# A change to a kernel

A Trainium2 kernel in raw Bass for eight cores. Each change is traced through the code before it is run; then its result is given, and at the end why.

## The inputs

From the reference program:

~~~python
kernel_name = 'mk_macaron_d1_jaxref_2048_daf3ff'
def setup_inputs(seed: int = 0):
    np.random.seed(seed)
    _w = jnp.asarray
    def _L0_attn_setup():
        import jax, jax.numpy as jnp
        import numpy as np
        HIDDEN = 2048
        NUM_HEADS = 16
        HEAD_DIM = 128
        BLOCK_SIZE = 64
        NUM_ACTIVE_BLOCKS = 4
        NEG_INF = -1e+30
        def _block_diagonal_additive_mask(seq_len: int) -> jnp.ndarray:
            bandwidth = NUM_ACTIVE_BLOCKS // 2
            bid = jnp.arange(seq_len) // BLOCK_SIZE
            active = jnp.abs(bid[:, None] - bid[None, :]) <= bandwidth
            return jnp.where(active, 0.0, NEG_INF).astype(jnp.float32)
        key = jax.random.key(seed)
        k0, k1, k2, k3, k4 = jax.random.split(key, 5)
        B, S = (2, 2048)
        scale = 1.0 / np.sqrt(HIDDEN)
        return {'hidden_states': jax.random.normal(k0, (B, S, HIDDEN), dtype=jnp.float32), 'Wq': jax.random.normal(k1, (HIDDEN, NUM_HEADS * HEAD_DIM), dtype=jnp.float32) * scale, 'Wk': jax.random.normal(k2, (HIDDEN, NUM_HEADS * HEAD_DIM), dtype=jnp.float32) * scale, 'Wv': jax.random.normal(k3, (HIDDEN, NUM_HEADS * HEAD_DIM), dtype=jnp.float32) * scale, 'Wo': jax.random.normal(k4, (NUM_HEADS * HEAD_DIM, HIDDEN), dtype=jnp.float32) * scale}
    _L0_attn_in = _L0_attn_setup()
    def _L0_ffn_setup():
        import jax, jax.numpy as jnp
        import numpy as np
        B, S, D, K, R = (4, 2048, 2048, 8, 64)
        key = jax.random.key(seed)
        ks = jax.random.split(key, 7)
        x = jax.random.normal(ks[0], (B, S, D), dtype=jnp.float32)
        U = jax.random.normal(ks[1], (K, D, R), dtype=jnp.float32) * 0.02
        V = jax.random.normal(ks[2], (K, R, D), dtype=jnp.float32) * 0.02
        W1 = jax.random.normal(ks[3], (D, D), dtype=jnp.float32) * 0.02
        b1 = jnp.zeros((D,), dtype=jnp.float32)
        W2 = jax.random.normal(ks[4], (D, K), dtype=jnp.float32) * 0.02
        b2 = jnp.zeros((K,), dtype=jnp.float32)
        return {'x': x, 'U': U, 'V': V, 'W1': W1, 'b1': b1, 'W2': W2, 'b2': b2}
    _L0_ffn_in = _L0_ffn_setup()
    _d = {
        "L0_attn_hidden_states": _L0_attn_in["hidden_states"],
        "L0_attn_Wq": _L0_attn_in["Wq"],
        "L0_attn_Wk": _L0_attn_in["Wk"],
        "L0_attn_Wv": _L0_attn_in["Wv"],
        "L0_attn_Wo": _L0_attn_in["Wo"],
        "L0_ffn_U": _L0_ffn_in["U"],
        "L0_ffn_V": _L0_ffn_in["V"],
        "L0_ffn_W1": _L0_ffn_in["W1"],
        "L0_ffn_b1": _L0_ffn_in["b1"],
        "L0_ffn_W2": _L0_ffn_in["W2"],
        "L0_ffn_b2": _L0_ffn_in["b2"],
    }
    _x0 = _d["L0_attn_hidden_states"]
    _d["L0_attn_hidden_states"] = jax.random.normal(jax.random.fold_in(jax.random.key(seed), 1), (4, 4096, 2048), dtype=_x0.dtype)
    del _x0
    return _d
~~~

## The kernel

This version passes the check below. Parts that the changes do not touch are left out, as marked.

~~~python
from collections import deque
from contextlib import ExitStack
import numpy as np
import ml_dtypes
import concourse.bass as bass
import concourse.mybir as mybir
from concourse.bass_utils import run_bass_kernel_spmd
F32 = mybir.dt.float32
BF16 = mybir.dt.bfloat16
AF = mybir.ActivationFunctionType
ALU = mybir.AluOpType
AX = mybir.AxisListType
BF = ml_dtypes.bfloat16
D = 2048
NT = 17
NQ = 16
NEG = -1.0e30
EPS = 1e-5
QSCALE = float(128 ** -0.5)
GROUPS = [(0, 3), (3, 2), (5, 3), (8, 3), (11, 3), (14, 3)]
QGROUPS = [(0, 3), (3, 2), (5, 3), (8, 3), (11, 3), (14, 2)]
NG = 6
GROUP_OF = {t: g for g, (a, n) in enumerate(GROUPS) for t in range(a, a + n)}
PAIRS = 8
class Signal:
    def __init__(self, h, name, known):
        self.h, self.name, self.n, self.at, self.known = h, name, 0, {}, known
    def mark(self, key, by=1):
        self.n += by
        self.at[key] = self.n
        return self.h, by
    def of(self, key):
        if self.known is None:
            return 1
        return self.known[self.name][key]
class Waiter:
    def __init__(self, e):
        self.e, self.seen = e, {}
    def wait_ge(self, sig, key):
        v = sig.of(key)
        if self.seen.get(sig.name, 0) < v:
            self.seen[sig.name] = v
            self.e.wait_ge(sig.h, v)
    def own(self, sig):
        if self.seen.get(sig.name, 0) < sig.n:
            self.seen[sig.name] = sig.n
            self.e.wait_ge(sig.h, sig.n)
def tiles(L, g):
    a, n = (GROUPS if L == "a" else QGROUPS)[g]
    return range(a, a + n)
def schedule():
    steps = []
    go = steps.append
    bank = {"at": 0, "of": 5, "last": [None] * 5}
    def r(evict):
        i = bank["at"]
        bank["at"] = (i + 1) % bank["of"]
        before, bank["last"][i] = bank["last"][i], evict
        return i, before
# ... lines 60 to 65 left out
    xslot = {}
# ... lines 67 to 69 left out
    def load_x(t, w1=None):
        s, before = xs.popleft()
        xslot[("a", t)] = s
        go(("load_x", t, s, before, w1))
    def ln_stats(k, L, ts, use):
        go(("ln_stats", k, L, tuple(ts), use))
    def ln_apply(k, L, i, t, use):
        n = xn[L]
        xn[L] = n + 1
        go(("ln_apply", k, L, i, t, use, n))
        return n
    def ln_turn(L, n, dst, g, w, i, t, use):
        for half in range(2):
            go(("ln_turn", L, n, half, dst, g, w, i, t, use, tb["n"]))
            tb["n"] += 1
    def w1(L, g, e):
        i, before = r(("act_h", (L, g, e)))
        s = hs[L]
        hs[L] += 1
        go(("w1", L, g, e, i, before))
        logits(L)
        go(("relu", L, g, e, i, s))
        lg_late[L] = (g, e, s)
    def logits(L):
        if lg_late[L] is not None:
            g, e, s = lg_late[L]
            lg_late[L] = None
            go(("logits", L, g, e, s, soft_at[0]))
    def softmax(L, g):
        soft.add((L, g))
        soft_at[0] = (L, g)
        go(("softmax", L, g))
# ... lines 102 to 105 left out
        def z(t, i):
            s = zs[L]
            zs[L] += 1
            go(("z", L, g, t, i, s))
            return s
        def zturn(t, s):
            k = zts[L]
            zts[L] += 1
            go(("zturn", L, g, t, s, tb["n"], k))
            tb["n"] += 1
            return k
# ... lines 117 to 136 left out
    def ln2_do(g, i):
        t = GROUPS[g][0] + i
        n = ln_apply(1, "a", i, t, "ln2")
        xs.append((xslot[("a", t)], t))
        return n
# ... lines 142 to 144 left out
        def begin():
            ln_stats(1, "a", tiles("a", g), "ln2")
            for i in range(min(2, n)):
                kept[i] = ln2_do(g, i)
        def one(i):
            def run():
                ln_turn("a", kept[i], "xn2s", g, n, i, GROUPS[g][0] + i, "ln2")
                if i == n - 1:
                    go(("store_xn2", g))
                if i == 0 and n == 3:
                    kept[2] = ln2_do(g, 2)
            return run
# ... lines 157 to 161 left out
        def begin():
            ln_stats(0, "a", tiles("a", g), "ln1")
            for i in range(min(2, n)):
                kept[i] = ln_apply(0, "a", i, a + i, "ln1")
        def one(i):
            def run():
                ln_turn("a", kept[i], "xnT", g, n, i, a + i, "ln1")
                if i == 0 and n == 3:
                    kept[2] = ln_apply(0, "a", 2, a + 2, "ln1")
            return run
# ... lines 172 to 215 left out
            def more_x(g=g):
                for t in tiles("a", g + 1):
                    if ("a", t) not in xslot:
                        load_x(t)
# ... lines 220 to 241 left out
    events = {}
# ... lines 243 to 247 left out
    def between():
        for f in events.pop(slot[0], []):
            f()
        slot[0] += 1
    def start_unit(k, pr, t):
        u = units[0]
        units[0] += 1
        events.setdefault(k + 4, []).append(lambda: go(("values", u, pr, t)))
        events.setdefault(k + 3, []).append(lambda: go(("turn", u, pr, t)))
        events.setdefault(k, []).append(lambda: go(("scores", u, pr, t)))
    ready_after = [(0, 2), (2, 4), (4, 7), (7, 10), (10, 13), (13, 16)]
    for pr in range(PAIRS):
# ... lines 260 to 284 left out
    loaded = set()
    def load_x1(t):
        s, *before = xc_free.popleft()
        xslot[("c", t)] = s
        loaded.add(t)
        go(("load_x1", t, s, tuple(before)))
    def wo(t, cg):
        i, before = r(("dve_x2", (t, cg)))
        go(("wo", t, cg, i, before))
    def store_x2(t):
        go(("store_x2", t))
        xc_free.append((xslot[("c", t)], "x2", t))
    go(("load_o", 0))
    for t in range(0, 3):
        load_x1(t)
    go(("load_o", 1))
    for t in range(3, 5):
        load_x1(t)
    for cg in range(4):
        for t in range(3):
# ... lines 305 to 343 left out
    def load_x2(t):
        s, *before = xc_free.popleft()
        xslot[("c", t)] = s
        go(("load_x2", t, s, tuple(before)))
# ... lines 348 to 351 left out
        def begin():
            ln_stats(0, "c", tiles("c", g), "ln3")
            for i in range(min(2, n)):
                kept[i] = ln_apply(0, "c", i, a + i, "ln3")
        def one(i):
            def run():
                ln_turn("c", kept[i], "xnT", g, n, i, a + i, "ln3")
                if i == 0 and n == 3:
                    kept[2] = ln_apply(0, "c", 2, a + 2, "ln3")
            return run
# ... lines 362 to 407 left out
def emit(known):
    nc = bass.Bass("TRN2", target_bir_lowering=False)
    steps, xslot, where, tb_first, n_units = schedule()
    dx = nc.dram_tensor("x", [NT * 128, D], F32, kind="ExternalInput")
    dw1 = nc.dram_tensor("w1", [D, D], F32, kind="ExternalInput")
    dwq = nc.dram_tensor("wq", [D, D], F32, kind="ExternalInput")
    dwk = nc.dram_tensor("wk", [D, D], F32, kind="ExternalInput")
    dwv = nc.dram_tensor("wv", [D, D], F32, kind="ExternalInput")
    dwo = nc.dram_tensor("wo", [D, D], F32, kind="ExternalInput")
    dvf = nc.dram_tensor("vflat", [D, 512], F32, kind="ExternalInput")
    duf = nc.dram_tensor("uflat", [512, D], F32, kind="ExternalInput")
    dw2 = nc.dram_tensor("w2p", [128, 128], F32, kind="ExternalInput")
    db1 = nc.dram_tensor("b1t", [128, 16], F32, kind="ExternalInput")
    db2 = nc.dram_tensor("b2b", [128, 8], F32, kind="ExternalInput")
    didb = nc.dram_tensor("d_idb", [128, 128], BF16, kind="ExternalInput")
    dy = nc.dram_tensor("y", [NQ * 128, D], F32, kind="ExternalOutput")
    x1d = nc.dram_tensor("x1d", [NQ * 128, D], F32, kind="Internal")
    x2d = nc.dram_tensor("x2d", [NQ * 128, D], F32, kind="Internal")
    xn2d = nc.dram_tensor("xn2d", [128, 16 * NT * 128], BF16, kind="Internal")
    od = nc.dram_tensor("od", [128, 16 * NQ * 128], BF16, kind="Internal")
    ctx = ExitStack()
    base = (nc.sbuf_base + 31) // 32 * 32
    def at(name, off, cols, dt):
        return nc.alloc_sbuf_tensor_at(name, [128, cols], dt, offset=base + off)
    def psum(name, cols):
        return ctx.enter_context(nc.psum_tensor(name, [128, cols], F32))
    sigs = {}
    def S(name):
        if name not in sigs:
            sigs[name] = Signal(ctx.enter_context(nc.semaphore(name)), name, known)
        return sigs[name]
    def view(t, off, *dims):
        return bass.AP(t, off, [[t.ap().ap[0][0], 128], *[list(d) for d in dims]])
    W1a = [at(f"W1a{s}", 16384 * s, 8192, BF16) for s in range(4)]
# ... lines 442 to 449 left out
    zTa = [at(f"zTa{s}", 205056 + 1024 * s, 512, BF16) for s in range(3)]
    xoff = [0, 12288, 20480, 32768, 45056, 57344]
    xn2T = [at(f"xn2T{g}", xoff[g], 16 * 128 * GROUPS[g][1], BF16) for g in range(NG)]
    Praw = [at(f"Praw{s}", 73728 + 3072 * s, 768, F32) for s in range(2)]
    Pn = [at(f"Pn{s}", 79872 + 1536 * s, 768, BF16) for s in range(2)]
    PTs = [at(f"PTs{s}", 82944 + 1536 * s, 768, BF16) for s in range(2)]
    ost = [at(f"ost{s}", 86016 + 1536 * s, 768, BF16) for s in range(3)]
    slab = [122880, 98304]
    wS = {(n, s): at(f"w{n}S{s}", slab[s] + 8192 * j, 4096, BF16)
          for j, n in enumerate("kqv") for s in range(2)}
    kqv = [147456, 173056]
    Kb = [at(f"Kb{s}", kqv[s], 2 * NT * 128, BF16) for s in range(2)]
    Vb = [at(f"Vb{s}", kqv[s] + 8704, NT * 256, BF16) for s in range(2)]
    Qb = [at(f"Qb{s}", kqv[s] + 17408, 2 * NQ * 128, BF16) for s in range(2)]
    woff = [122880, 0, 16384, 32768]
    Wo = [at(f"Wo{s}", woff[s], 8192, BF16) for s in range(4)]
    Ob = [at(f"Ob{s}", 147456 + 12288 * s, 16 * 384, BF16) for s in range(2)]
# ... lines 467 to 477 left out
    def tiny(name, cols, dt):
        size = cols * (4 if dt == F32 else 2)
        t = at(name, small[0], cols, dt)
        small[0] += (size + 31) // 32 * 32
        return t
# ... lines 483 to 485 left out
    idb = tiny("idb", 128, BF16)
# ... lines 487 to 490 left out
    exb = tiny("exb", 24, F32)
    alb = [tiny(f"alb{s}", 24, F32) for s in range(2)]
    smb = tiny("smb", 12, F32)
    att = [tiny(f"att{s}", 8, F32) for s in range(2)]
    R = [psum(f"R{i}", 512) for i in range(5)]
    pL = psum("pL", 512)
    pS = psum("pS", 1024)
    pT = pS.bitcast(BF16)
    pPT = pL.bitcast(BF16)
    X = {"a": Xa, "c": Xc}
    W1 = {"a": W1a, "c": W1c}
    V = {"a": Va, "c": Vc}
    U = {"a": Ua, "c": Uc}
# ... lines 504 to 508 left out
    def xbuf(L, t):
        return X[L][xslot[(L, t)]]
    def xnt(L, g):
        return xnT[L][g % 2] if L == "a" else xnT[L][where[g]]
    def w_cols(dram, col0, width):
        n = dram.shape[1]
        return bass.AP(dram, col0, [[n, 128], [128 * n, 16], [1, width]])
    def w_rows(dram, row0):
        return bass.AP(dram, row0 * D, [[D, 128], [128 * D, 4], [1, D]])
    def wcol(t, off, width):
        return view(t, off, (512, 16), (1, width))
    def unit(t):
        j0 = 1 if t == 0 else 0
        return j0, j0 * 128, 384 - j0 * 128
    last_unit = {}
    unit_of = {}
    for st in steps:
# ... lines 526 to 529 left out
    for st in steps:
        if st[0] == "v":
            last_v[st[1]][st[2]] = (st[1], st[2], st[3])
    soft_order = {L: [st[2] for st in steps if st[0] == "softmax" and st[1] == L] for L in "ac"}
    ost_of = {}
    for pr in range(PAIRS):
        for g in range(NG):
            ost_of[(pr, g)] = pr * NG + g
    before_c = {0: 4, 1: 5, 2: 0, 3: 1}
    def w1_key(e):
        return ("lo" if e % 4 < 2 else "hi", e // 4)
    def sync(e):
        sp = Waiter(e)
        for st in steps:
            kind = st[0]
            if kind == "load_x":
                _, t, s, before, w1 = st
                if before is not None:
                    sp.wait_ge(S("dve_xn"), ("ln2", before))
                    if before < NQ:
                        sp.wait_ge(S(f"x1_stored{s}"), before)
# ... lines 551 to 569 left out
            elif kind == "load_xn2T":
                _, g, after = st
                a, n = GROUPS[g]
                if after is None:
                    sp.wait_ge(S("pe_v"), last_v["a"][NG - 1])
                    sp.wait_ge(S("pe_w1"), ("a", NG - 1, 15))
                else:
                    sp.wait_ge(S("pe_w1"), ("a", NG - 1, after))
                sp.wait_ge(S(f"xn2_stored{g}"), g)
                e.dma_start(view(xn2T[g], 0, (n * 128, 16), (1, n * 128)),
                            bass.AP(xn2d, a * 128, [[16 * NT * 128, 128], [NT * 128, 16],
                                                    [1, n * 128]])).then_inc(
                    *S(f"xn2T_loaded{g}").mark(g, 16))
            elif kind == "values":
                _, u, pr, t = st
                g = GROUP_OF[t]
                a, n = QGROUPS[g]
                if t == a + n - 1:
                    o = ost_of[(pr, g)] % 3
                    sp.wait_ge(S("dve_o"), u)
                    dst = bass.AP(od, 2 * pr * NQ * 128 + a * 128,
                                  [[16 * NQ * 128, 128], [NQ * 128, 2], [1, n * 128]])
                    e.dma_start(dst, view(ost[o], 0, (n * 128, 2), (1, n * 128))).then_inc(
                        *S(f"o_stored{o}").mark((pr, g), 16))
            elif kind in ("load_x1", "load_x2"):
                _, t, s, before = st
                if before[0] == "proj":
                    sp.wait_ge(S("pe_proj"), before[1:])
                elif before[0] == "attention":
                    sp.wait_ge(S("pe_o"), n_units - 1)
                    for g in (3, 4, 5):
                        sp.wait_ge(S(f"o_stored{ost_of[(PAIRS - 1, g)] % 3}"), (PAIRS - 1, g))
                elif before[0] == "x2":
                    sp.wait_ge(S(f"x2_stored{s}"), before[1])
                else:
                    sp.wait_ge(S(f"y_stored{s}"), before[1])
                src = x1d if kind == "load_x1" else x2d
                if kind == "load_x1":
                    sp.wait_ge(S(f"x1_stored{xslot[('a', t)]}"), t)
                else:
                    sp.wait_ge(S(f"x2_stored{x2_slot[t]}"), t)
                e.dma_start(Xc[s][:, :], src[t * 128:(t + 1) * 128, :]).then_inc(
                    *S(f"xc_loaded{s}").mark((kind, t), 16))
            elif kind == "load_o":
                g = st[1]
                a, n = QGROUPS[g]
                if g < 2:
                    sp.wait_ge(S("pe_o"), last_unit[PAIRS - 2])
                else:
                    sp.wait_ge(S("pe_wo"), (sum(QGROUPS[g - 2]) - 1, 3))
                for pr in range(PAIRS):
                    sp.wait_ge(S(f"o_stored{ost_of[(pr, g)] % 3}"), (pr, g))
                e.dma_start(view(Ob[g % 2], 0, (n * 128, 16), (1, n * 128)),
                            bass.AP(od, a * 128, [[16 * NQ * 128, 128], [NQ * 128, 16],
                                                  [1, n * 128]])).then_inc(
                    *S(f"o_loaded{g % 2}").mark(g, 16))
            elif kind == "store_x2":
                t = st[1]
                s = x2_slot[t]
                sp.wait_ge(S("dve_x2"), (t, 3))
                e.dma_start(x2d[t * 128:(t + 1) * 128, :], Xc[s][:, :]).then_inc(
                    *S(f"x2_stored{s}").mark(t, 16))
            elif kind == "store":
                t = st[2]
                s = xslot[("c", t)]
                sp.wait_ge(S("dve_u"), ("c", t, 3))
                e.dma_start(dy[t * 128:(t + 1) * 128, :], Xc[s][:, :]).then_inc(
                    *S(f"y_stored{s}").mark(t, 16))
        for t in range(NQ):
            sp.wait_ge(S(f"y_stored{xslot[('c', t)]}"), t)
    def gpsimd(e):
        gp = Waiter(e)
        for st in steps:
# ... lines 643 to 656 left out
            elif kind == "slabs":
# ... lines 658 to 666 left out
                for n, src in (("k", dwk), ("q", dwq), ("v", dwv)):
                    e.dma_start(view(wS[(n, s)], 0, (256, 16), (1, 256)),
                                w_cols(src, pr * 256, 256)).then_inc(
                        *S(f"slab_{n}{s}").mark(pr, 16))
            elif kind == "load_wo":
                cg = st[1]
                gp.wait_ge(S("pe_proj"), (PAIRS - 2, 5) if cg == 0 else
                           (PAIRS - 1, {1: 1, 2: 2, 3: 4}[cg]))
                e.dma_start(wcol(Wo[cg], 0, 512), w_cols(dwo, cg * 512, 512)).then_inc(
                    *S(f"wo_loaded{cg}").mark(cg, 16))
            elif kind == "load_w1c":
                s = st[1]
                if s == 0:
                    gp.wait_ge(S("pe_o"), n_units - 1)
                    for g in (3, 4, 5):
                        gp.wait_ge(S(f"o_stored{ost_of[(PAIRS - 1, g)] % 3}"), (PAIRS - 1, g))
                else:
                    gp.wait_ge(S("pe_wo"), (NQ - 1, s - 1))
                e.dma_start(wcol(W1c[s], 0, 512), w_cols(dw1, s * 512, 512)).then_inc(
                    *S(f"w1_loaded_clo{s}").mark(s, 16))
            elif kind == "weights_c":
                gp.wait_ge(S("pe_wo"), (NQ - 1, 3))
                e.dma_start(wcol(Vc, 0, 512), w_cols(dvf, 0, 512)).then_inc(
                    *S("v_loaded_c").mark(0, 16))
                e.dma_start(view(Uc, 0, (D, 4), (1, D)), w_rows(duf, 0)).then_inc(
                    *S("u_loaded_c").mark(0, 16))
    def tensor(e):
        pe = Waiter(e)
        def turn_bank(n):
            if n == tb_first["last"] or n == tb_first["last"] + 1:
                pe.wait_ge(S("act_p"), (n_units - 1, 1))
            elif n >= 2:
                pe.wait_ge(S("act_turned"), ("n", n - 2))
            pe.wait_ge(S("const_idb"), 0)
        for st in steps:
# ... lines 702 to 714 left out
            elif kind == "w1":
# ... lines 716 to 725 left out
                for c in range(16):
                    ins = e.matmul(R[i][:, 0:w],
                                   W1[L][e1 // 4][:, c * 512 + (e1 % 4) * 128:
                                                  c * 512 + (e1 % 4 + 1) * 128],
                                   src[:, c * w:(c + 1) * w], start=(c == 0), stop=(c == 15))
                ins.then_inc(*S("pe_w1").mark((L, g, e1)))
            elif kind == "logits":
                _, L, g, e1, s, softmax_before = st
# ... lines 734 to 736 left out
                pe.wait_ge(S("w2_loaded"), 0)
                if softmax_before is not None:
                    pe.wait_ge(S("dve_logits"), softmax_before)
                if L == "c":
                    pe.wait_ge(S("dve_pt"), n_units - 1)
                second = 1 if L == "a" else 5
                for t in range(n):
                    ins = e.matmul(pL[:, col + t * 8: col + t * 8 + 8],
# ... lines 745 to 747 left out
                                   stop=(e1 == 15), skip_group_check=True)
                ins.then_inc(*S("pe_lg").mark((L, g, e1)))
                S("pe_lg").at[("h", L, s)] = S("pe_lg").n
            elif kind == "v":
# ... lines 752 to 804 left out
            elif kind == "scores":
                _, u, pr, t = st
                s = pr % 2
                j0, c0, w = unit(t)
                pe.wait_ge(S("act_kv"), ("k", pr, GROUP_OF[t + 1], 1))
                pe.wait_ge(S("dve_q"), ("q", pr, GROUP_OF[t], 1))
                if u:
                    pe.wait_ge(S("act_p"), (u - 1, 1))
                else:
                    pe.wait_ge(S("dve_mask"), 3)
                for h in range(2):
                    for half in range(2):
                        lo = max(c0, 64 * half)
                        hi = 320 + 64 * half
                        key = (t - 1) * 128 + lo
                        ins = e.matmul(
                            pS[64 * half:64 * half + 64, h * 512 + lo: h * 512 + hi],
                            Qb[s][:, h * NQ * 128 + t * 128 + 64 * half:
                                  h * NQ * 128 + t * 128 + 64 * half + 64],
                            Kb[s][:, h * NT * 128 + key: h * NT * 128 + key + hi - lo],
                            start=True, stop=True)
                ins.then_inc(*S("pe_s").mark(u))
            elif kind == "turn":
                _, u, pr, t = st
                b = u % 2
                j0, c0, w = unit(t)
                pe.wait_ge(S("dve_pn"), (u, 1))
                if u:
                    pe.wait_ge(S("dve_pt"), u - 1)
                else:
                    pe.wait_ge(S("dve_logits"), ("a", soft_order["a"][-1]))
                for h in range(2):
                    for j in range(j0, 3):
                        o = h * 384 + j * 128
                        ins = e.transpose(pPT[:, o:o + 128], Pn[b][:, o:o + 128], idb[:, :])
                ins.then_inc(*S("pe_pt").mark(u))
            elif kind == "values":
                _, u, pr, t = st
                s = pr % 2
                b = u % 2
                j0, c0, w = unit(t)
                g = GROUP_OF[t + 1]
                pe.wait_ge(S("dve_pt"), u)
                pe.wait_ge(S("dve_o") if u else S("dve_u"), u - 1 if u else o_bank_before)
                pe.wait_ge(S("act_kv"), ("v", pr, g, GROUPS[g][1] - 1))
                for h in range(2):
                    for j in range(j0, 3):
                        o = (t - 1 + j) * 256 + h * 128
                        ins = e.matmul(R[4][:, h * 128:(h + 1) * 128], Vb[s][:, o:o + 128],
                                       PTs[b][:, (h * 3 + j) * 128:(h * 3 + j + 1) * 128],
                                       start=(j == j0), stop=(j == 2))
                ins.then_inc(*S("pe_o").mark(u))
            elif kind == "wo":
                _, t, cg, i, before = st
                g = GROUP_OF[t]
                a, n = QGROUPS[g]
                w = n * 128
                pe.wait_ge(S(f"wo_loaded{cg}"), cg)
                pe.wait_ge(S(f"o_loaded{g % 2}"), g)
                pe.wait_ge(S(before[0]), before[1])
                for h in range(16):
                    ins = e.matmul(R[i][:, :],
                                   Ob[g % 2][:, h * w + (t - a) * 128: h * w + (t - a + 1) * 128],
                                   Wo[cg][:, h * 512:(h + 1) * 512],
                                   start=(h == 0), stop=(h == 15))
                ins.then_inc(*S("pe_wo").mark((t, cg)))
    def vector(e):
        dve = Waiter(e)
        for st in steps:
# ... lines 874 to 914 left out
                def three(t, off=0):
                    return view(t, off, (8, n), (1, 8))
                def wide(off):
                    return view(smb, off, (1, n), (0, 8))
# ... lines 919 to 923 left out
                e.tensor_reduce(m, three(lgb), AX.X, ALU.max).then_inc(*ch.mark("at"))
# ... lines 925 to 928 left out
                e.tensor_reduce(s, three(exb), AX.X, ALU.add).then_inc(*ch.mark("at"))
# ... lines 930 to 951 left out
            elif kind == "mask":
                n = tb_first["attention"] + 5
                dve.wait_ge(S("act_turned"), ("n", n))
                for q in range(4):
                    h, half = q // 2, q % 2
                    lo = h * 512 + (320 if half == 0 else 0)
                    e.memset(pS[64 * half:64 * half + 64, lo:lo + 64], NEG).then_inc(
                        *S("dve_mask").mark(q))
            elif kind == "proj" and st[1] == "q":
                _, pk, pr, g, k, i, before = st
                a, n = QGROUPS[g]
                o = k * NQ * 128 + a * 128
                w = n * 128
                dve.wait_ge(S("pe_proj"), (pk, pr, g, k))
                e.tensor_scalar_mul(Qb[pr % 2][:, o:o + w], R[i][:, 0:w], QSCALE).then_inc(
                    *S("dve_q").mark((pk, pr, g, k)))
            elif kind == "scores":
                _, u, pr, t = st
                b = u % 2
                j0, c0, w = unit(t)
                a = att[b]
                dve.wait_ge(S("pe_s"), u)
                e.reduce_max(a[:, 0:2], view(pS, c0, (512, 2), (1, w)), AX.X, negate=True).then_inc(
                    *S("dve_max").mark(u))
                dve.wait_ge(S("act_p"), (u, 1))
                e.reciprocal(a[:, 4:6], a[:, 2:4]).then_inc(*S("dve_rs").mark(u))
                dve.own(S("dve_rs"))
                if u >= 2:
                    dve.wait_ge(S("pe_pt"), u - 2)
                for h in range(2):
                    e.tensor_scalar_mul(Pn[b][:, h * 384 + c0:(h + 1) * 384],
                                        Praw[b][:, h * 384 + c0:(h + 1) * 384],
                                        a[:, 4 + h:5 + h]).then_inc(*S("dve_pn").mark((u, h)))
            elif kind == "turn":
                _, u, pr, t = st
                b = u % 2
                j0, c0, w = unit(t)
                dve.wait_ge(S("pe_pt"), u)
                if u >= 2:
                    dve.wait_ge(S("pe_o"), u - 2)
                if j0:
                    out, src = (view(x, 128, (384, 2), (1, 256)) for x in (PTs[b], pPT))
                else:
                    out, src = PTs[b][:, :], pPT[:, 0:768]
                e.tensor_copy(out, src).then_inc(*S("dve_pt").mark(u))
            elif kind == "values":
                _, u, pr, t = st
                g = GROUP_OF[t]
                a, n = QGROUPS[g]
                q = ost_of[(pr, g)]
                dve.wait_ge(S("pe_o"), u)
                if q >= 3:
                    dve.wait_ge(S(f"o_stored{q % 3}"), ((q - 3) // NG, (q - 3) % NG))
                e.tensor_copy(view(ost[q % 3], (t - a) * 128, (n * 128, 2), (1, 128)),
                              view(R[4], 0, (128, 2), (1, 128))).then_inc(*S("dve_o").mark(u))
            elif kind == "wo":
                _, t, cg, i, before = st
                s = x2_slot[t]
                xs = Xc[s][:, cg * 512:(cg + 1) * 512]
                dve.wait_ge(S(f"xc_loaded{s}"), ("load_x1", t))
                dve.wait_ge(S("pe_wo"), (t, cg))
                e.tensor_add(xs, xs, R[i][:, :]).then_inc(*S("dve_x2").mark((t, cg)))
    def scalar(e):
        act = Waiter(e)
        for name, dst, src in (("b1", b1T, db1), ("b2", B2b, db2), ("idb", idb, didb)):
            e.dma_start(dst[:, :], src[:, :]).then_inc(*S("const_" + name).mark(0, 16))
        for st in steps:
            kind = st[0]
# ... lines 1020 to 1065 left out
            elif kind == "proj" and st[1] != "q":
# ... lines 1067 to 1070 left out
                if pk == "k":
# ... lines 1072 to 1074 left out
                    else:
                        act.wait_ge(S("xn2_stored5"), 5)
                    o = k * NT * 128 + a * 128
                    e.copy(Kb[pr % 2][:, o:o + w], R[i][:, 0:w]).then_inc(
                        *S("act_kv").mark((pk, pr, g, k)))
                else:
                    t = a + k
                    e.copy(Vb[pr % 2][:, t * 256:(t + 1) * 256], R[i][:, 0:256]).then_inc(
                        *S("act_kv").mark((pk, pr, g, k)))
            elif kind == "scores":
                _, u, pr, t = st
                b = u % 2
                j0, c0, w = unit(t)
                a = att[b]
                act.wait_ge(S("dve_max"), u)
                if u >= 2:
                    act.wait_ge(S("dve_pn"), (u - 2, 1))
                for h in range(2):
                    e.activation(Praw[b][:, h * 384 + c0:(h + 1) * 384],
                                 pS[:, h * 512 + c0: h * 512 + 384], AF.Exp, bias=a[:, h:h + 1],
                                 accum_out=a[:, 2 + h:3 + h]).then_inc(*S("act_p").mark((u, h)))
    x2_slot = {}
    x2_again = set()
    for st in steps:
# ... lines 1099 to 1103 left out
    for st in steps:
# ... lines 1105 to 1114 left out
def build_nc():
    known = emit(None)[1]
    return emit(known)[0]
def _host_inputs(L0_attn_hidden_states, L0_attn_Wq, L0_attn_Wk, L0_attn_Wv,
# ... lines 1119 to 1126 left out
    U = np.asarray(L0_ffn_U, dtype=np.float32)
    V = np.asarray(L0_ffn_V, dtype=np.float32)
# ... lines 1129 to 1136 left out
    idb = np.eye(128, dtype=BF)
# ... lines 1138 to 1141 left out
        b, half = core // 2, core % 2
# ... lines 1143 to 1147 left out
_NC_CACHE = {}
def kernel(**inputs):
    in_maps = _host_inputs(**inputs)
    if "nc" not in _NC_CACHE:
        _NC_CACHE["nc"] = build_nc()
    nc = _NC_CACHE["nc"]
    res = run_bass_kernel_spmd(nc, in_maps, core_ids=list(range(8)))
    y = np.empty((4, 4096, D), dtype=np.float32)
    for core in range(8):
        b, half = core // 2, core % 2
        part = res.results[core]["y"]
        y[b, half * 2048:(half + 1) * 2048] = part if half == 0 else part[::-1]
    return y
~~~

## The check

Each version is built for the chip and then run in the instruction-level simulator with its race detector on. The run must end, and the outputs must be finite and agree with the reference within bounds. A version can fail by a data race, a semaphore race, a deadlock, NaN or inf, wrong values, a read of memory that it has not written, or a refusal by the build. The simulator fills memory that was never written with NaN and refuses most reads of bytes that still belong to an earlier tile.

## Change 1, to the kernel above

~~~diff
--- before.py
+++ after.py
@@ -252,8 +252,8 @@
     def start_unit(k, pr, t):
         u = units[0]
         units[0] += 1
+        events.setdefault(k + 6, []).append(lambda: go(("store_o", u, pr, t)))
         events.setdefault(k + 4, []).append(lambda: go(("values", u, pr, t)))
-        events.setdefault(k + 3, []).append(lambda: go(("turn", u, pr, t)))
         events.setdefault(k, []).append(lambda: go(("scores", u, pr, t)))
     ready_after = [(0, 2), (2, 4), (4, 7), (7, 10), (10, 13), (13, 16)]
     for pr in range(PAIRS):
@@ -294,11 +294,9 @@
     def store_x2(t):
         go(("store_x2", t))
         xc_free.append((xslot[("c", t)], "x2", t))
-    go(("load_o", 0))
-    for t in range(0, 3):
-        load_x1(t)
-    go(("load_o", 1))
-    for t in range(3, 5):
+    for g in (0, 1):
+        go(("load_o", g))
+    for t in range(0, 5):
         load_x1(t)
     for cg in range(4):
         for t in range(3):
@@ -424,7 +422,7 @@
     x1d = nc.dram_tensor("x1d", [NQ * 128, D], F32, kind="Internal")
     x2d = nc.dram_tensor("x2d", [NQ * 128, D], F32, kind="Internal")
     xn2d = nc.dram_tensor("xn2d", [128, 16 * NT * 128], BF16, kind="Internal")
-    od = nc.dram_tensor("od", [128, 16 * NQ * 128], BF16, kind="Internal")
+    od = nc.dram_tensor("od", [NQ * 128, D], BF16, kind="Internal")
     ctx = ExitStack()
     base = (nc.sbuf_base + 31) // 32 * 32
     def at(name, off, cols, dt):
@@ -450,10 +448,9 @@
     zTa = [at(f"zTa{s}", 205056 + 1024 * s, 512, BF16) for s in range(3)]
     xoff = [0, 12288, 20480, 32768, 45056, 57344]
     xn2T = [at(f"xn2T{g}", xoff[g], 16 * 128 * GROUPS[g][1], BF16) for g in range(NG)]
-    Praw = [at(f"Praw{s}", 73728 + 3072 * s, 768, F32) for s in range(2)]
-    Pn = [at(f"Pn{s}", 79872 + 1536 * s, 768, BF16) for s in range(2)]
-    PTs = [at(f"PTs{s}", 82944 + 1536 * s, 768, BF16) for s in range(2)]
-    ost = [at(f"ost{s}", 86016 + 1536 * s, 768, BF16) for s in range(3)]
+    P = [at(f"P{s}", 73728 + 1536 * s, 768, BF16) for s in range(3)]
+    PT = [at(f"PT{s}", 78336 + 1536 * s, 768, BF16) for s in range(3)]
+    ost = [at(f"ost{s}", 82944 + 512 * s, 256, BF16) for s in range(4)]
     slab = [122880, 98304]
     wS = {(n, s): at(f"w{n}S{s}", slab[s] + 8192 * j, 4096, BF16)
           for j, n in enumerate("kqv") for s in range(2)}
@@ -491,12 +488,11 @@
     exb = tiny("exb", 24, F32)
     alb = [tiny(f"alb{s}", 24, F32) for s in range(2)]
     smb = tiny("smb", 12, F32)
-    att = [tiny(f"att{s}", 8, F32) for s in range(2)]
+    att = [tiny(f"att{s}", 8, F32) for s in range(8)]
     R = [psum(f"R{i}", 512) for i in range(5)]
     pL = psum("pL", 512)
     pS = psum("pS", 1024)
     pT = pS.bitcast(BF16)
-    pPT = pL.bitcast(BF16)
     X = {"a": Xa, "c": Xc}
     W1 = {"a": W1a, "c": W1c}
     V = {"a": Va, "c": Vc}
@@ -531,10 +527,9 @@
         if st[0] == "v":
             last_v[st[1]][st[2]] = (st[1], st[2], st[3])
     soft_order = {L: [st[2] for st in steps if st[0] == "softmax" and st[1] == L] for L in "ac"}
-    ost_of = {}
-    for pr in range(PAIRS):
-        for g in range(NG):
-            ost_of[(pr, g)] = pr * NG + g
+    def o_stores(t):
+        u = unit_of[(PAIRS - 1, t)]
+        return [(f"o_stored{v % 4}", v) for v in range(u - 3, u + 1)]
     before_c = {0: 4, 1: 5, 2: 0, 3: 1}
     def w1_key(e):
         return ("lo" if e % 4 < 2 else "hi", e // 4)
@@ -580,25 +575,27 @@
                             bass.AP(xn2d, a * 128, [[16 * NT * 128, 128], [NT * 128, 16],
                                                     [1, n * 128]])).then_inc(
                     *S(f"xn2T_loaded{g}").mark(g, 16))
-            elif kind == "values":
+            elif kind == "scores":
                 _, u, pr, t = st
-                g = GROUP_OF[t]
-                a, n = QGROUPS[g]
-                if t == a + n - 1:
-                    o = ost_of[(pr, g)] % 3
-                    sp.wait_ge(S("dve_o"), u)
-                    dst = bass.AP(od, 2 * pr * NQ * 128 + a * 128,
-                                  [[16 * NQ * 128, 128], [NQ * 128, 2], [1, n * 128]])
-                    e.dma_start(dst, view(ost[o], 0, (n * 128, 2), (1, n * 128))).then_inc(
-                        *S(f"o_stored{o}").mark((pr, g), 16))
+                sp.wait_ge(S("act_p"), (u, 1))
+                if u >= 3:
+                    sp.wait_ge(S("pe_o"), u - 3)
+                e.dma_start_transpose(view(PT[u % 3], 0, (128, 6), (1, 128)),
+                                      P[u % 3][:, :]).then_inc(
+                    *S(f"p_turned{u % 3}").mark(u, 16))
+            elif kind == "store_o":
+                _, u, pr, t = st
+                sp.wait_ge(S("dve_o"), u)
+                e.dma_start(od[t * 128:(t + 1) * 128, pr * 256:(pr + 1) * 256],
+                            ost[u % 4][:, :]).then_inc(*S(f"o_stored{u % 4}").mark(u, 16))
             elif kind in ("load_x1", "load_x2"):
                 _, t, s, before = st
                 if before[0] == "proj":
                     sp.wait_ge(S("pe_proj"), before[1:])
                 elif before[0] == "attention":
                     sp.wait_ge(S("pe_o"), n_units - 1)
-                    for g in (3, 4, 5):
-                        sp.wait_ge(S(f"o_stored{ost_of[(PAIRS - 1, g)] % 3}"), (PAIRS - 1, g))
+                    for name, u in o_stores(NQ - 1):
+                        sp.wait_ge(S(name), u)
                 elif before[0] == "x2":
                     sp.wait_ge(S(f"x2_stored{s}"), before[1])
                 else:
@@ -617,12 +614,13 @@
                     sp.wait_ge(S("pe_o"), last_unit[PAIRS - 2])
                 else:
                     sp.wait_ge(S("pe_wo"), (sum(QGROUPS[g - 2]) - 1, 3))
-                for pr in range(PAIRS):
-                    sp.wait_ge(S(f"o_stored{ost_of[(pr, g)] % 3}"), (pr, g))
-                e.dma_start(view(Ob[g % 2], 0, (n * 128, 16), (1, n * 128)),
-                            bass.AP(od, a * 128, [[16 * NQ * 128, 128], [NQ * 128, 16],
-                                                  [1, n * 128]])).then_inc(
-                    *S(f"o_loaded{g % 2}").mark(g, 16))
+                for name, u in o_stores(a + n - 1):
+                    sp.wait_ge(S(name), u)
+                for i in range(n):
+                    e.dma_start_transpose(
+                        view(Ob[g % 2], i * 128, (n * 128, 16), (1, 128)),
+                        od[(a + i) * 128:(a + i + 1) * 128, :]).then_inc(
+                        *S(f"o_loaded{i}").mark((g, i), 16))
             elif kind == "store_x2":
                 t = st[1]
                 s = x2_slot[t]
@@ -678,8 +676,8 @@
                 s = st[1]
                 if s == 0:
                     gp.wait_ge(S("pe_o"), n_units - 1)
-                    for g in (3, 4, 5):
-                        gp.wait_ge(S(f"o_stored{ost_of[(PAIRS - 1, g)] % 3}"), (PAIRS - 1, g))
+                    for name, u in o_stores(NQ - 1):
+                        gp.wait_ge(S(name), u)
                 else:
                     gp.wait_ge(S("pe_wo"), (NQ - 1, s - 1))
                 e.dma_start(wcol(W1c[s], 0, 512), w_cols(dw1, s * 512, 512)).then_inc(
@@ -737,8 +735,6 @@
                 pe.wait_ge(S("w2_loaded"), 0)
                 if softmax_before is not None:
                     pe.wait_ge(S("dve_logits"), softmax_before)
-                if L == "c":
-                    pe.wait_ge(S("dve_pt"), n_units - 1)
                 second = 1 if L == "a" else 5
                 for t in range(n):
                     ins = e.matmul(pL[:, col + t * 8: col + t * 8 + 8],
@@ -813,46 +809,32 @@
                 else:
                     pe.wait_ge(S("dve_mask"), 3)
                 for h in range(2):
-                    for half in range(2):
-                        lo = max(c0, 64 * half)
-                        hi = 320 + 64 * half
-                        key = (t - 1) * 128 + lo
-                        ins = e.matmul(
-                            pS[64 * half:64 * half + 64, h * 512 + lo: h * 512 + hi],
-                            Qb[s][:, h * NQ * 128 + t * 128 + 64 * half:
-                                  h * NQ * 128 + t * 128 + 64 * half + 64],
-                            Kb[s][:, h * NT * 128 + key: h * NT * 128 + key + hi - lo],
-                            start=True, stop=True)
+                    qo = h * NQ * 128 + t * 128
+                    ko = h * NT * 128 + (t - 1) * 128
+                    lo = max(c0, 64)
+                    e.matmul(pS[:, h * 512 + lo: h * 512 + 320], Qb[s][:, qo:qo + 128],
+                             Kb[s][:, ko + lo: ko + 320], start=True, stop=True)
+                    if t:
+                        e.matmul(pS[0:64, h * 512: h * 512 + 64], Qb[s][:, qo:qo + 64],
+                                 Kb[s][:, ko: ko + 64], start=True, stop=True)
+                    ins = e.matmul(pS[64:128, h * 512 + 320: h * 512 + 384],
+                                   Qb[s][:, qo + 64:qo + 128],
+                                   Kb[s][:, ko + 320: ko + 384], start=True, stop=True)
                 ins.then_inc(*S("pe_s").mark(u))
-            elif kind == "turn":
-                _, u, pr, t = st
-                b = u % 2
-                j0, c0, w = unit(t)
-                pe.wait_ge(S("dve_pn"), (u, 1))
-                if u:
-                    pe.wait_ge(S("dve_pt"), u - 1)
-                else:
-                    pe.wait_ge(S("dve_logits"), ("a", soft_order["a"][-1]))
-                for h in range(2):
-                    for j in range(j0, 3):
-                        o = h * 384 + j * 128
-                        ins = e.transpose(pPT[:, o:o + 128], Pn[b][:, o:o + 128], idb[:, :])
-                ins.then_inc(*S("pe_pt").mark(u))
             elif kind == "values":
                 _, u, pr, t = st
                 s = pr % 2
-                b = u % 2
                 j0, c0, w = unit(t)
                 g = GROUP_OF[t + 1]
-                pe.wait_ge(S("dve_pt"), u)
+                pe.wait_ge(S(f"p_turned{u % 3}"), u)
                 pe.wait_ge(S("dve_o") if u else S("dve_u"), u - 1 if u else o_bank_before)
                 pe.wait_ge(S("act_kv"), ("v", pr, g, GROUPS[g][1] - 1))
                 for h in range(2):
                     for j in range(j0, 3):
                         o = (t - 1 + j) * 256 + h * 128
-                        ins = e.matmul(R[4][:, h * 128:(h + 1) * 128], Vb[s][:, o:o + 128],
-                                       PTs[b][:, (h * 3 + j) * 128:(h * 3 + j + 1) * 128],
-                                       start=(j == j0), stop=(j == 2))
+                        ins = e.matmul(R[4][:, h * 128:(h + 1) * 128],
+                                       PT[u % 3][:, (h * 3 + j) * 128:(h * 3 + j + 1) * 128],
+                                       Vb[s][:, o:o + 128], start=(j == j0), stop=(j == 2))
                 ins.then_inc(*S("pe_o").mark(u))
             elif kind == "wo":
                 _, t, cg, i, before = st
@@ -860,7 +842,7 @@
                 a, n = QGROUPS[g]
                 w = n * 128
                 pe.wait_ge(S(f"wo_loaded{cg}"), cg)
-                pe.wait_ge(S(f"o_loaded{g % 2}"), g)
+                pe.wait_ge(S(f"o_loaded{t - a}"), (g, t - a))
                 pe.wait_ge(S(before[0]), before[1])
                 for h in range(16):
                     ins = e.matmul(R[i][:, :],
@@ -957,6 +939,9 @@
                     lo = h * 512 + (320 if half == 0 else 0)
                     e.memset(pS[64 * half:64 * half + 64, lo:lo + 64], NEG).then_inc(
                         *S("dve_mask").mark(q))
+                dve.wait_ge(S(f"x1_stored{xslot[('a', 15)]}"), 15)
+                for b in range(3):
+                    e.memset(P[b][:, :], 0.0).then_inc(*S("dve_mask").mark(("P", b)))
             elif kind == "proj" and st[1] == "q":
                 _, pk, pr, g, k, i, before = st
                 a, n = QGROUPS[g]
@@ -967,43 +952,23 @@
                     *S("dve_q").mark((pk, pr, g, k)))
             elif kind == "scores":
                 _, u, pr, t = st
-                b = u % 2
                 j0, c0, w = unit(t)
-                a = att[b]
+                a = att[u % 8]
                 dve.wait_ge(S("pe_s"), u)
                 e.reduce_max(a[:, 0:2], view(pS, c0, (512, 2), (1, w)), AX.X, negate=True).then_inc(
                     *S("dve_max").mark(u))
+            elif kind == "values":
+                _, u, pr, t = st
+                a = att[u % 8]
                 dve.wait_ge(S("act_p"), (u, 1))
                 e.reciprocal(a[:, 4:6], a[:, 2:4]).then_inc(*S("dve_rs").mark(u))
+                dve.wait_ge(S("pe_o"), u)
+                if u >= 4:
+                    dve.wait_ge(S(f"o_stored{u % 4}"), u - 4)
                 dve.own(S("dve_rs"))
-                if u >= 2:
-                    dve.wait_ge(S("pe_pt"), u - 2)
-                for h in range(2):
-                    e.tensor_scalar_mul(Pn[b][:, h * 384 + c0:(h + 1) * 384],
-                                        Praw[b][:, h * 384 + c0:(h + 1) * 384],
-                                        a[:, 4 + h:5 + h]).then_inc(*S("dve_pn").mark((u, h)))
-            elif kind == "turn":
-                _, u, pr, t = st
-                b = u % 2
-                j0, c0, w = unit(t)
-                dve.wait_ge(S("pe_pt"), u)
-                if u >= 2:
-                    dve.wait_ge(S("pe_o"), u - 2)
-                if j0:
-                    out, src = (view(x, 128, (384, 2), (1, 256)) for x in (PTs[b], pPT))
-                else:
-                    out, src = PTs[b][:, :], pPT[:, 0:768]
-                e.tensor_copy(out, src).then_inc(*S("dve_pt").mark(u))
-            elif kind == "values":
-                _, u, pr, t = st
-                g = GROUP_OF[t]
-                a, n = QGROUPS[g]
-                q = ost_of[(pr, g)]
-                dve.wait_ge(S("pe_o"), u)
-                if q >= 3:
-                    dve.wait_ge(S(f"o_stored{q % 3}"), ((q - 3) // NG, (q - 3) % NG))
-                e.tensor_copy(view(ost[q % 3], (t - a) * 128, (n * 128, 2), (1, 128)),
-                              view(R[4], 0, (128, 2), (1, 128))).then_inc(*S("dve_o").mark(u))
+                e.tensor_mul(view(ost[u % 4], 0, (128, 2), (1, 128)),
+                             view(R[4], 0, (128, 2), (1, 128)),
+                             view(a, 4, (1, 2), (0, 128))).then_inc(*S("dve_o").mark(u))
             elif kind == "wo":
                 _, t, cg, i, before = st
                 s = x2_slot[t]
@@ -1083,14 +1048,15 @@
                         *S("act_kv").mark((pk, pr, g, k)))
             elif kind == "scores":
                 _, u, pr, t = st
-                b = u % 2
                 j0, c0, w = unit(t)
-                a = att[b]
+                a = att[u % 8]
                 act.wait_ge(S("dve_max"), u)
-                if u >= 2:
-                    act.wait_ge(S("dve_pn"), (u - 2, 1))
+                if u >= 3:
+                    act.wait_ge(S(f"p_turned{u % 3}"), u - 3)
+                else:
+                    act.wait_ge(S("dve_mask"), ("P", u))
                 for h in range(2):
-                    e.activation(Praw[b][:, h * 384 + c0:(h + 1) * 384],
+                    e.activation(P[u % 3][:, h * 384 + c0:(h + 1) * 384],
                                  pS[:, h * 512 + c0: h * 512 + 384], AF.Exp, bias=a[:, h:h + 1],
                                  accum_out=a[:, 2 + h:3 + h]).then_inc(*S("act_p").mark((u, h)))
     x2_slot = {}
~~~

### Trace

1. The diff, hunk by hunk.
   - `start_unit`: `store_o` is added at k+6; `turn` at k+3 is removed.
   - Prologue: both `load_o` steps now come before the five `load_x1`.
   - `od` becomes [2048, 2048], token-major.
   - SBUF: `Praw/Pn/PTs/ost` become `P`×3, `PT`×3, `ost`×4; `att` grows to 8; `pPT` is dropped.
   - `o_stores(t)` replaces `ost_of`.
   - SP: DMA transposes P to PT (`p_turned{u%3}`), stores each unit (`o_stored{u%4}`), and transposes `od` into `Ob` (`o_loaded{i}`).
   - GpSimd: `load_w1c` waits on `o_stores(15)`.
   - PE: logits lose the `dve_pt` wait, scores use three matmuls per head, PE transposes go, values swaps its operands, and wo waits on `o_loaded{t-a}`.
   - DVE: P memsets, reciprocal moved to values, scaling of R[4].
   - ACT: writes bf16 `P[u%3]`.

2. SBUF layout. P takes 73728 to 78336, PT 78336 to 82944, and ost 82944 to 84992. The old region ran to 90624, so nothing grows past it. `att` grows by 192 bytes; the sum cannot be formed from the printed lines, but that growth is small.

3. Scores, t=1 (c0=0). The matmuls write rows 0–127 cols 64–320, rows 0–63 cols 0–64, and rows 64–127 cols 320–384. The NEG memsets fill rows 0–63 cols 320–384 and rows 64–127 cols 0–64. Together these are all 384 columns, disjoint. For t=0, lo=128 and the second matmul is skipped; columns 128–384 are complete. Does a later `start=True` in the same bank destroy data? The Trainium skill's PSUM page says the flag clears bits over the bank, not data, and none of these groups accumulates further. Closed.

4. P at t=0. ACT writes only columns 128–384 of each head, while the DMA transpose reads all 768. Unwritten bytes? `e.memset(P[b][:, :], 0.0)` writes all three buffers, and ACT waits for `("P", u)` at u=0,1,2. Later t=0 units read finite stale columns, which values skips with j0=1. The memset could meet earlier occupants of 73728; it waits `x1_stored` for tile 15. Which tiles held those bytes is in lines left out.

5. Ring of P and PT. For u=3, ACT writes P0 after `p_turned0` for u=0, so the DMA has finished reading. SP overwrites PT0 after `pe_o` u=0. `p_turned0` is incremented again only by u=3, whose DMA follows `act_p(3)`, which followed the wait for `p_turned0` at 16. So each semaphore has one DMA in flight. Closed by ACT's wait.

6. `o_stored{u%4}`. Store u=4 waits `dve_o(4)`, and DVE waited `o_stored0` for u=0 before that write. Again one in flight. `o_stores(2)` in the last pair names the last four units, one per semaphore; the earlier ones are implied by the ring. Closed.

7. Could SP block the units for ever? Taking one unit per slot, SP at scores(u) waits `pe_o(u-3)`, done at slot k+1. That needs `p_turned(u-3)`, issued earlier on SP, and `dve_o(u-4)`, which needs `o_stored(u-8)`, issued at slot k-2. ACT at u needs only `p_turned(u-3)`. No cycle appears. Whether the events at k+6 are flushed before `load_o` rests on lines 260–284, which are left out.

8. Values. `PT[u%3]` block h*3+j is keys × queries, so PT.T @ V gives [query, dim] in R[4]. DVE multiplies by `view(a, 4, (1, 2), (0, 128))`, one reciprocal per head; only one tensor input is in PSUM, and the output is SBUF bf16. `dve.own(S("dve_rs"))` orders reciprocal before multiply. `att[u%8]` is reused only after eight units, past values at k+4 under the same one-unit-per-slot spacing. Closed.

9. Layout through DRAM. `od` row t, column pr*256+h*128+d; transposing [128, 2048] gives sixteen blocks [dim, token] at stride n*128, offset i*128. wo reads `h*w + (t-a)*128`. They agree. The operands are bf16, the destination is SBUF, and the issuing engine is SP, as the skill's DMA page requires. All transposes shown are on the SP stream, so the two-stream corruption does not arise.

10. Removed waits. The logits `dve_pt` wait protected pL against `pPT`; `pPT` no longer exists. Closed. `Ob[g % 2]` reuse is still guarded by `pe_wo` for g-2.

11. `o_loaded{i}`. Before, the name was `o_loaded{g % 2}`, so groups 0 and 1 had different semaphores. Now group 0 marks `o_loaded0`, `o_loaded1`, `o_loaded2` to 16, and group 1 marks `o_loaded0` and `o_loaded1` to 32. Does anything hold group 1's DMAs until group 0's have landed? For g=1 the waits are `pe_o` of `last_unit[PAIRS - 2]` and `o_stores(4)`. Both concern attention; neither concerns `o_loaded`. SP issues the three transposes of group 0 and then the two of group 1, with nothing waiting on the first three.

12. PE's first wo waits `o_loaded0` ≥ 16 for key (0,0). Two DMAs, (0,0) and (1,0), may be adding their 16 at once. The Trainium skill's DMA page says a DMA's increments come per engine as each finishes, that two DMAs in flight on one semaphore can make such a wait pass before the first has landed, and that completion on one issuing queue is not FIFO. So the shared SP queue does not close it. The threshold 16 can be met partly by increments of (1,0). The same holds for `o_loaded1`.

13. The next groups. `load_o` 2 waits `pe_wo` (2,3), which means group 0 was consumed, yet not that group 1's loads landed. It marks `o_loaded0` to 48 while (1,0) may still be pending for PE's wait at 32. The overlap recurs at later group boundaries. Within one group the `i` index does keep the DMAs apart.

14. Weighing. The ring semaphores, layouts and masks close. Hidden lines leave the event flush and the old occupants of P open. What the printed lines show is an unordered pair of DMA increments on `o_loaded0` and `o_loaded1`, against a wait for only the first; it holds by structure, whatever the timing. A possible early read of `Ob` is its consequence. The forecast is that the race detector reports a semaphore race at the first `load_o` pair.

Verdict before the run: it fails with a semaphore race (chance of passing: 14 in 100).

### Result

The version failed with a semaphore race.

~~~text
SemaphoreRace: SP (I-882) increments semaphore 143:o_loaded0 from 16 to 32 and is not ordered after PE (I-16081)'s wait for it >= 16, which can be met by SP (I-877) (incremented it to 16) and also by this update: on hardware the wait may pass after either.
~~~

## Trying a fix

Steps 11 and 12 found this. SP's I-877 takes `o_loaded0` to 16, I-882 takes it to 32, and PE's I-16081 waits for 16. Each `Ob` half needs its own semaphore per token tile; `o_loaded1` and step 13's later groups need it too.

~~~diff
--- before.py
+++ after.py
@@ -621,5 +621,5 @@
                         view(Ob[g % 2], i * 128, (n * 128, 16), (1, 128)),
                         od[(a + i) * 128:(a + i + 1) * 128, :]).then_inc(
-                        *S(f"o_loaded{i}").mark((g, i), 16))
+                        *S(f"o_loaded{g % 2}_{i}").mark((g, i), 16))
             elif kind == "store_x2":
                 t = st[1]
@@ -843,5 +843,5 @@
                 w = n * 128
                 pe.wait_ge(S(f"wo_loaded{cg}"), cg)
-                pe.wait_ge(S(f"o_loaded{t - a}"), (g, t - a))
+                pe.wait_ge(S(f"o_loaded{g % 2}_{t - a}"), (g, t - a))
                 pe.wait_ge(S(before[0]), before[1])
                 for h in range(16):
~~~

Groups 0 and 1 now mark different semaphores. A name recurs only from group g-2 to g, and `load_o` for g first waits for `pe_wo` of the last tile of g-2, which follows PE's waits for all its tiles. The names rise from three to six, a small risk to the semaphore count. A second fault behind the first, such as the old occupants of `P` in left-out lines, remains possible but less likely. Chance of passing: 84 in 100.

The patched version passed the check.

The pass confirms that splitting the names removes the race; on a chip the patched version was not run. It cures the fault and adds no wait, so both loads may still be in flight together. "Each `Ob` half needs its own semaphore per token tile" is too strong: one per half would do if PE waited for the group's full sum. That PE's last `wo` of later groups follows all their waits rests partly on left-out lines 305–343.

## Why change 1 failed

The deciding rule is settled for waits of this kind: an increment that the wait did not count is safe when it is ordered after the wait, or after the increments that the wait counted. The Trainium skill's DMA page adds that one issuing queue supplies neither order.

Before the change, `o_loaded{g % 2}` kept groups 0 and 1 apart, and the `pe_wo` wait in `load_o` put group 2's load after PE's use of group 0.

A chip could be harmed: partial increments of both DMAs can reach the count before the first has landed, so `wo` may read stale `Ob`. Not run.

The trace in hindsight. The forecast was right. Steps 11 and 12 decided it, and they hold: they find no wait on group 0's transposes between the two `load_o` steps and arrive at the pair that was reported. The count 48 in step 13 is right too, because group 2 is the third to mark `o_loaded0`; the report did not reach those later overlaps.

One sentence of step 7 is false as written: "ACT at u needs only `p_turned(u-3)`" leaves out `act.wait_ge(S("dve_max"), u)`, and for u below 3 the other wait is on `dve_mask`. The forecast did not rest on it.

Step 4 left the old occupants of `P`'s bytes to left-out lines, and step 7 left the flush of the events before `load_o` to lines 260–284. Steps 7 and 8 assumed one unit per slot. The patched version keeps all of these parts, and its pass settles them for the simulator only.

To carry over. When a change renames or re-indexes DMA semaphores, list which DMAs can be in flight together under each new name, and find the wait that orders a second increment after the consumer's wait for the first, or after the increments that this wait counts; the same issuing queue does not order them.
